# A change to a kernel

A Trainium2 kernel in Tile for eight cores. Each change is traced through the code before it is run; then its result is given, and at the end why.

## The inputs

From the reference program:

~~~python
kernel_name = 'mk_flamingo_gated_d2_seqx_r4_c39691'
~~~

The reference program's inputs, by name, type and shape, before any split over the cores:

~~~text
x: bfloat16 [2, 512, 1024]
ctx_4096: bfloat16 [2, 1024, 1024]
g_xattn: bfloat16 [2]
g_ffn: bfloat16 [2]
L0_xattn_x1_scale: bfloat16 [1]
L0_xattn_x1_zp: bfloat16 [1]
L0_xattn_x2_scale: bfloat16 [1]
L0_xattn_x2_zp: bfloat16 [1]
L0_ffn_W_org: bfloat16 [1024, 1024]
L0_ffn_lora_down: bfloat16 [8, 1024, 64]
L0_ffn_lora_up: bfloat16 [8, 64, 1024]
L0_ffn_lora_keys: bfloat16 [8, 128]
L0_ffn_Wq: bfloat16 [128, 1024]
L1_xattn_Wq: bfloat16 [1024, 1024]
L1_xattn_Wk: bfloat16 [1024, 256]
L1_xattn_Wv: bfloat16 [1024, 256]
L1_xattn_Wo: bfloat16 [1024, 1024]
L1_ffn_gate_w: bfloat16 [1025, 3]
L1_ffn_gate_b: bfloat16 [3]
L1_ffn_w1: bfloat16 [3, 1024, 1024]
L1_ffn_b1: bfloat16 [3, 1024]
L1_ffn_w2: bfloat16 [3, 1024, 1024]
L1_ffn_b2: bfloat16 [3, 1024]
~~~

## The kernel

This version passes the check below.

~~~python
import contextlib
import math
import numpy as np
import concourse.bass as bass
import concourse.tile as tile
from concourse import mybir
from concourse.libnrt import PhysicalAddress, get_dma_mask_from_physical, logical_to_physical_core_id
from concourse.kernels.custom_comms import subchip_allgather
from concourse.kernels.custom_comms.operand import DstId, remote_transfer
F32 = mybir.dt.float32
BF = mybir.dt.bfloat16
U8 = mybir.dt.uint8
I32 = mybir.dt.int32
AF = mybir.ActivationFunctionType
ALU = mybir.AluOpType
AX = mybir.AxisListType
PSUM = bass.MemoryType.PSUM
GROUPS = [list(range(8))]
N_ARMS = subchip_allgather.NODE * (1 if subchip_allgather.plan(4, 0) == subchip_allgather.plan(4, 1) else 4)
D = 1024
KT = 8
HD = 32
VL = int(512 * 0.3)
SHIFT = 66.0
SUM_LO = 1e-30
SUM_HI = 1e32
CH = 256
IN_FLIGHT = 4
def to_rank0(lg, node):
    src, dst = (logical_to_physical_core_id(c, node, trn_type="TRN2") for c in (lg, lg - lg % 8))
    return dst, get_dma_mask_from_physical(src, dst)
def input_shard_spec():
    return {
        "x": ("core_a", ("core_b", "hbm"), None),
        "ctx_4096": ("core_a", None, None),
        "L0_ffn_W_org": (("core_a", "core_b", "hbm"), None),
    }
def kernel(tc, ins, outs):
    nc = tc.nc
    out = outs[0]
    S, V, A, P, T = nc.sync, nc.vector, nc.scalar, nc.gpsimd, nc.tensor
    ident_np = np.eye(128, dtype=np.float32)
    tab = np.zeros((8, 128, 18), np.float32)
    for r in range(8):
        row = (r % 4) * 128 + np.arange(128)
        for R in range(8):
            tab[r, :, R] = float(R // 4 == r // 4)
            tab[r, :, 8 + R] = float(R == 4 * (r // 4))
        tab[r, :, 16] = (row < VL) / (VL * 1024.0)
        tab[r, :, 17] = (row >= VL) / ((512 - VL) * 1024.0)
    ident_d = nc.inline_tensor(ident_np, name="ident_np")
    tab_d = nc.inline_tensor(tab.reshape(8 * 128, 18), name="tab_np")
    ENG = mybir.EngineType
    with contextlib.ExitStack() as es:
        cp = es.enter_context(tc.tile_pool(name="cp", bufs=1))
        xp = es.enter_context(tc.tile_pool(name="xp", bufs=2))
        sp = es.enter_context(tc.tile_pool(name="sp", bufs=2))
        ap_ = es.enter_context(tc.tile_pool(name="attn", bufs=2))
        p1 = es.enter_context(tc.tile_pool(name="p1", bufs=2, space=PSUM))
        phase = contextlib.ExitStack()
        gp = phase.enter_context(tc.tile_pool(name="pa", bufs=6, space=PSUM))
        def bank(name, shape=(128, 512), dtype=F32):
            return gp.tile(list(shape), dtype, name=name, tag="g")
        es.enter_context(tc.manual_schedule(engines={ENG.PE, ENG.DVE, ENG.Activation, ENG.Pool, ENG.SP}))
        pidt = nc.tensor.partition_id()
        kk = (pidt % 4) * 2
        flight = []
        slots = [cp.tile([128, KT * D], BF, name=f"slot{i}") if i not in (4, 5, 6) else None for i in range(8)]
        w2all = cp.tile([128, 3, KT * D], BF, name="w2all")
        for i in range(3):
            slots[4 + i] = w2all[:, i]
        def wide(i):
            return slots[i][:, :].rearrange("p (k n) -> p k n", k=KT)
        def ld(dst, src, gate=True):
            d = S.dma_start(out=dst, in_=src)
            if gate:
                if len(flight) >= IN_FLIGHT:
                    tc.add_manual_dep(
                        d.ins, flight[-IN_FLIGHT].ins.name,
                        mybir.DependencyInfo(mybir.DependencyClass.Sync, mybir.DependencyReason.DATA),
                        reason="bounded loads in flight")
                flight.append(d)
            return d
        def load_w(slot, ap, interleaved, step=2):
            t = wide(slot)
            if interleaved:
                v = ap.rearrange("(n p k) c -> p n k c", n=2, k=4)
                for n in range(2):
                    for k in range(0, 4, step):
                        ld(t[:, 4 * n + k:4 * n + k + step, :], v[:, n, k:k + step])
            else:
                v = ap.rearrange("(k p) c -> p k c", p=128)
                for k in range(0, KT, 2):
                    ld(t[:, k:k + 2, :], v[:, k:k + 2])
            return t
        early = slots[0]
        craw = wide(1)
        q2 = wide(2)
        early2 = slots[3]
        wkv = early[:, 0:4096].rearrange("p (a k n) -> p a k n", a=2, k=KT)
        cT = early[:, 4096:6144].rearrange("p (k n) -> p k n", k=KT)
        lwq = early[:, 6144:7168]
        wTf = early[:, 7168:8192]
        wT = wTf.rearrange("p (k n) -> p k n", k=KT)
        q2u = early2[:, 0:4096].bitcast(U8).rearrange("p (k n) -> p k n", k=KT)
        wo_raw = early2[:, 4096:5120]
        kvo = early2[:, 5120:6144]
        q1b = early2[:, 6144:7168]
        q1u = early2[:, 7168:7680].bitcast(U8)
        sc_bf = cp.tile([128, 8], BF, name="sc_bf")
        x_bf = cp.tile([128, D], BF, name="x_bf")
        def ld_scale(eng, i, nm):
            eng.dma_start(out=sc_bf[:, 4 + i:5 + i], in_=ins[nm][None, :].to_broadcast([128, 1]))
        ld(x_bf[:], ins["x"][0])
        ld_scale(A, 2, "L0_xattn_x2_scale")
        ld_scale(A, 3, "L0_xattn_x2_zp")
        ld_scale(A, 0, "L0_xattn_x1_scale")
        ld_scale(S, 1, "L0_xattn_x1_zp")
        ident = cp.tile([128, 128], BF, name="ident")
        P.dma_start(out=ident[:], in_=ident_d[:, :])
        tabs = cp.tile([128, 18], F32, name="tabs")
        same_b, first_b, vtm = tabs[:, 0:8], tabs[:, 8:16], tabs[:, 16:18]
        pidg = nc.gpsimd.partition_id()
        P.dma_start(out=tabs[:], in_=tab_d[bass.ds(pidg * 128, 128), :])
        cv = ins["ctx_4096"][0].rearrange("(k p) n -> p k n", p=128)
        for k in range(KT):
            ld(craw[:, k, :], cv[:, k])
            if k == 5:
                for i, nm in enumerate(("g_xattn", "g_ffn")):
                    ld(sc_bf[:, 2 * i:2 * i + 2], ins[nm][None, :].to_broadcast([128, 2]), gate=False)
        ld(wo_raw[:], ins["L0_ffn_W_org"][:, :])
        for a, nm in enumerate(("L1_xattn_Wk", "L1_xattn_Wv")):
            for k in range(0, KT, 4):
                ld(wkv[:, a, k:k + 4], ins[nm].rearrange("(k p) n -> p k n", p=128)[:, k:k + 4])
        identf = cp.tile([128, 128], F32, name="identf")
        lkeys = cp.tile([8, 128], BF, name="lkeys")
        ld(lkeys[:], ins["L0_ffn_lora_keys"][:, :], gate=False)
        ld(lwq[:], ins["L0_ffn_Wq"][:, :])
        ld(identf[:], ident_d[:, :])
        wTall = slots[4].rearrange("p (r f) -> p r f", r=8)
        lora = slots[5].rearrange("p (a k n) -> p a k n", a=2, k=KT)
        ldv = ins["L0_ffn_lora_down"].rearrange("e (n p k) r -> p n e (k r)", n=2, k=4)
        ldn = lora[:, 0].rearrange("p k n -> p (k n)").rearrange("p (n e k r) -> p n e k r", n=2, e=8, k=4)
        for n in range(2):
            for e in range(0, 8, 4):
                ld(ldn[:, n, e:e + 4].rearrange("p e k r -> p e (k r)"), ldv[:, n, e:e + 4])
        lupv = ins["L0_ffn_lora_up"].rearrange("e r n -> (e r) n").rearrange("(j p) n -> p j n", p=128)
        lup = lora[:, 1].rearrange("p k n -> p (k n)").rearrange("p (j n) -> p j n", j=4)
        for j in range(4):
            ld(lup[:, j], lupv[:, j])
        wq = load_w(6, ins["L1_xattn_Wq"], True, 1)
        gw_bf = cp.tile([128, KT, 3], BF, name="gw_bf")
        ld(gw_bf[:].rearrange("p (n k) c -> p n (k c)", n=2),
           ins["L1_ffn_gate_w"][0:D, :].rearrange("(n p k) c -> p n (k c)", n=2, k=4), gate=False)
        gwl = cp.tile([128, 6], BF, name="gwl")
        ld(gwl[:, 0:3], ins["L1_ffn_gate_w"][D:D + 1, :].to_broadcast([128, 3]), gate=False)
        ld(gwl[:, 3:6], ins["L1_ffn_gate_b"][None, :].to_broadcast([128, 3]), gate=False)
        b1r = cp.tile([24, 128], BF, name="b1r")
        ld(b1r[:], ins["L1_ffn_b1"].rearrange("e (k p) -> (e k) p", p=128), gate=False)
        K2 = [cp.tile([128, D], BF, name=f"K2_{u}") for u in range(4)]
        V2 = cp.tile([128, KT, 8, HD + 1], BF, name="V2")
        m4z = [cp.tile([128, 4, 128], BF, name=f"m4z{u}") for u in range(4)]
        Q2 = [cp.tile([128, 4, 128], BF, name=f"Q2_{u}") for u in range(4)]
        Qm = [cp.tile([128, 4, 128], BF, name=f"Qm_{u}") for u in range(4)]
        ones_bf = cp.tile([128, 128], BF, name="ones_bf")
        ones_f = cp.tile([128, 128], F32, name="ones_f")
        eps = cp.tile([128, 1], F32, name="eps")
        pay = cp.tile([8, 2, 8], F32, name="pay")
        junk = x_bf
        V.memset(m4z[0][:], 0.0)
        V.memset(ones_bf[:], 1.0)
        V.memset(eps[:], 1e-5)
        V.memset(pay[:], 0.0)
        V.memset(ones_f[:], 1.0)
        for u in range(1, 4):
            V.memset(m4z[u][:], 0.0)
        for u in range(2):
            for i in range(2):
                V.memset(Q2[u][64 * i + 32:64 * i + 64], 0.0)
        kvs = cp.tile([128, 4, 1024], BF, name="kvs")
        plall = cp.tile([8, 8, 8], F32, name="plall")
        early_cc = contextlib.ExitStack()
        cc = early_cc.enter_context(tc.collective(
            replica_groups=GROUPS, shared_outs=[wTall, kvs[:], plall[:]], sems=3, stream="early"))
        sem_w, sem_kv, sem_s = cc.sems
        for i in range(2):
            P.memset(K2[0][64 * i + 32:64 * i + 64, :], 1.0)
        warm = bank("warm")
        def keep_warm(n):
            for _ in range(n):
                T.matmul(warm[:], lhsT=ones_bf[:], rhs=m4z[0][:].rearrange("p j q -> p (j q)"), start=True, stop=True)
        keep_warm(13)
        def halves(t):
            return [t[:, 0:512], t[:, 512:D]]
        def bn(src, st, i):
            V.bn_stats(st[:, i, :], src[i])
        def stats_end(st):
            mv = sp.tile([128, 2], F32, name="mv")
            V.bn_aggr(mv[:], st[:])
            rstd = sp.tile([128, 1], F32, name="rstd")
            A.activation(rstd[:], mv[:, 1:2], AF.Abs_reciprocal_sqrt, bias=eps[:])
            return mv, rstd
        def neg_mean(mv, rstd):
            nmr = sp.tile([128, 1], F32, name="nmr")
            V.tensor_scalar(nmr[:], mv[:, 0:1], rstd[:], -1.0, ALU.mult, ALU.mult)
            return nmr
        def normalise(src, mv, rstd, nmr):
            h = xp.tile([128, D], BF, name="h")
            V.tensor_scalar(h[:, 0:512], src[0], mv[:, 0:1], rstd[:], ALU.subtract, ALU.mult)
            A.activation(h[:, 512:D], src[1], AF.Identity, scale=rstd[:], bias=nmr[:])
            return h
        def layer_norm(ps, st=None):
            if st is None:
                st = sp.tile([128, 2, 6], F32, name="st")
                bn(ps, st, 0)
            bn(ps, st, 1)
            mv, rstd = stats_end(st)
            nmr = neg_mean(mv, rstd)
            return normalise(ps, mv, rstd, nmr), rstd, nmr
        def keep(ps):
            xt = xp.tile([128, D], F32, name="xres")
            for n in range(2):
                A.copy(xt[:, n * 512:(n + 1) * 512], ps[n])
            return xt
        def stir(t, n):
            if t is None:
                t = p1.tile([128, 512], F32, name="stir", tag="b1")
            for _ in range(n):
                T.matmul(t[:, 320:448], lhsT=ones_bf[:], rhs=ident[:], start=True, stop=True)
        def s_logits():
            pl = p1.tile([1, 8], F32, name="pl", tag="b1")
            for k in range(KT):
                T.matmul(pl[:], lhsT=hs[:, k:k + 1], rhs=Gm[:, k, :], start=k == 0, stop=k == KT - 1)
            V.tensor_copy(pay[0:1, 0, :], pl[:])
        def transpose_h(h, scale=None, between=None):
            hT = xp.tile([128, KT, 128], BF, name="hT")
            for n in range(2):
                pt = bank("pt", (128, 4, 128), BF)
                for k in range(4):
                    T.transpose(pt[:, k, :], h[:, n * 512 + k:(n + 1) * 512:4], ident[:])
                dst = hT[:, 4 * n:4 * n + 4, :]
                if n == 1 and between is not None:
                    between()
                if n == 0:
                    V.tensor_copy(dst, pt[:]) if scale is None else V.tensor_scalar(dst, pt[:], scale, None, ALU.mult)
                else:
                    A.copy(dst, pt[:]) if scale is None else A.activation(dst, pt[:], AF.Copy, scale=scale)
            return hT
        st = sp.tile([128, 2, 6], F32, name="st")
        bn(halves(x_bf), st, 0)
        bn(halves(x_bf), st, 1)
        sc = cp.tile([128, 8], F32, name="sc")
        rs = cp.tile([128, 2], F32, name="rs")
        V.tensor_copy(sc[:, 6:8], sc_bf[:, 6:8])
        V.reciprocal(rs[:, 1:2], sc[:, 6:7])
        def quant(k, eng):
            if eng is A:
                A.activation(q2u[:, k, :], craw[:, k, :], AF.Identity, scale=rs[:, 1:2], bias=sc[:, 7:8])
            else:
                P.tensor_scalar(q2u[:, k, :], craw[:, k, :], rs[:, 1:2], sc[:, 7:8], ALU.mult, ALU.add)
        def center(k):
            V.tensor_scalar(q2[:, k, :], q2u[:, k, :], sc[:, 7:8], None, ALU.subtract)
        mv, rstd = stats_end(st)
        quant(0, A)
        quant(1, P)
        V.tensor_copy(sc[:, 4:6], sc_bf[:, 4:6])
        V.reciprocal(rs[:, 0:1], sc[:, 4:5])
        nmr = neg_mean(mv, rstd)
        qa = sp.tile([128, 2], F32, name="qa")
        V.tensor_scalar(qa[:, 0:1], rstd[:], rs[:, 0:1], None, ALU.mult)
        V.tensor_scalar(qa[:, 1:2], nmr[:], rs[:, 0:1], sc[:, 5:6], ALU.mult, ALU.add)
        V.tensor_scalar(q1u[:], x_bf[:], qa[:, 0:1], qa[:, 1:2], ALU.mult, ALU.add)
        V.tensor_scalar(q1b[:], q1u[:], sc[:, 5:6], None, ALU.subtract)
        q1T = xp.tile([128, KT, 128], BF, name="hT")
        keep_warm(4)
        pts = []
        for n in range(2):
            pts.append(bank("pt", (128, 4, 128), BF))
            for k in range(4):
                T.transpose(pts[n][:, k, :], q1b[:, n * 512 + k * 128:n * 512 + (k + 1) * 128], ident[:])
        keep_warm(2)
        quant(2, A)
        quant(3, P)
        center(0)
        V.tensor_copy(q1T[:, 0:4, :], pts[0][:])
        A.copy(q1T[:, 4:8, :], pts[1][:])
        center(1)
        quant(4, A)
        quant(5, P)
        center(2)
        center(3)
        V.tensor_copy(sc[:, 0:4], sc_bf[:, 0:4])
        tg = cp.tile([128, 4], F32, name="tg")
        quant(6, A)
        quant(7, P)
        for i in range(2):
            P.memset(K2[1][64 * i + 32:64 * i + 64, :], 1.0)
        A.activation(tg[:], sc[:, 0:4], AF.Tanh)
        ps_a = [bank("ps_a")[:] for _ in range(2)]
        def g1(k):
            for n in range(2):
                T.matmul(ps_a[n], lhsT=q1T[:, k, :], rhs=q2[:, k, n * 512:(n + 1) * 512],
                         start=k == 0, stop=k == KT - 1)
        def own_keys(t):
            pt = p1.tile([128, KT, 128], BF, name="pt", tag="b1")
            for k in range(KT):
                T.transpose(pt[:, k, :], craw[:, bass.ds(kk + t, 1), k * 128:(k + 1) * 128].rearrange("p a n -> p (a n)"), ident[:])
            A.copy(cT[:, :, t * 128:(t + 1) * 128], pt[:])
        center(4)
        g1(0)
        g1(1)
        pt = p1.tile([128, KT, 128], BF, name="pt", tag="b1")
        for n in range(2):
            for k in range(4):
                T.transpose(pt[:, 4 * n + k, :], wo_raw[:, n * 512 + k:(n + 1) * 512:4], ident[:])
        A.copy(wT[:], pt[:])
        inc_w = cc.remote_dma_broadcast_einops(wTall, wTf, remote_sem=sem_w, repeat="R p f -> S p R f")
        cc.wait_inc(sem_w, inc_w, acquire=[wTall])
        own_keys(0)
        center(5)
        for k in range(2, 5):
            g1(k)
        own_keys(1)
        center(6)
        center(7)
        for k in range(5, 8):
            g1(k)
        c1 = cp.tile([128, 1], F32, name="c1")
        V.tensor_scalar(c1[:], tg[:, 0:1], sc[:, 4:5], sc[:, 6:7], ALU.mult, ALU.mult)
        x1 = xp.tile([128, D], F32, name="xres")
        st = sp.tile([128, 2, 6], F32, name="st")
        for n in range(2):
            s = slice(n * 512, (n + 1) * 512)
            V.scalar_tensor_tensor(x1[:, s], ps_a[n], c1[:], x_bf[:, s], ALU.mult, ALU.add)
        bn(halves(x1), st, 0)
        bn(halves(x1), st, 1)
        wTv = wTall.rearrange("p r (k o) -> p r k o", k=KT)
        for i in range(2):
            P.memset(K2[2][64 * i + 32:64 * i + 64, :], 1.0)
        pk = p1.tile([128, 8], BF, name="pk", tag="b1")
        T.transpose(pk[:], lkeys[:], ident[0:8, 0:8])
        kT = cp.tile([128, 8], BF, name="kT")
        A.copy(kT[:], pk[:])
        ps_kv = [bank("ps_kv") for _ in range(2)]
        def own_k(g):
            for k in range(KT):
                T.matmul(ps_kv[0][:, g * 256:(g + 1) * 256], lhsT=wkv[:, 0, k, g * 128:(g + 1) * 128],
                         rhs=cT[:, k, :], start=k == 0, stop=k == KT - 1)
        def own_v(t):
            for k in range(KT):
                T.matmul(ps_kv[1][:, t * 256:(t + 1) * 256], lhsT=cT[:, k, t * 128:(t + 1) * 128],
                         rhs=wkv[:, 1, k, :], start=k == 0, stop=k == KT - 1)
        own_k(0)
        pg = p1.tile([128, KT, 8], F32, name="pg", tag="b1")
        for n in range(2):
            for k in range(4):
                T.matmul(pg[:, 4 * n + k, :], lhsT=lwq[:, n * 512 + k:(n + 1) * 512:4], rhs=kT[:], start=True, stop=True)
        Gm = cp.tile([128, KT, 8], F32, name="Gm")
        A.activation(Gm[:], pg[:], AF.Copy, scale=1.0 / (512.0 * math.sqrt(128.0)))
        mv, rstd = stats_end(st)
        own_k(1)
        A.copy(kvo[:, 0:512], ps_kv[0][:])
        own_v(0)
        nmr = neg_mean(mv, rstd)
        h1 = normalise(halves(x1), mv, rstd, nmr)
        phs = p1.tile([128, KT], F32, name="phs", tag="b1")
        for n in range(2):
            for k in range(4):
                T.matmul(phs[:, 4 * n + k:4 * n + k + 1], lhsT=h1[:, n * 512 + k:(n + 1) * 512:4], rhs=ones_bf[:, 0:1],
                         start=True, stop=True)
        hs = sp.tile([128, KT], F32, name="hs")
        V.tensor_copy(hs[:], phs[:])
        h1T = transpose_h(h1, tg[:, 2:3], s_logits)
        inc_s = cc.remote_dma_broadcast_einops(plall[:], pay[:, 0, :], remote_sem=sem_s, repeat="R p f -> S p R f")
        cc.wait_inc(sem_s, inc_s, acquire=[plall[:]])
        for i in range(2):
            P.memset(K2[3][64 * i + 32:64 * i + 64, :], 1.0)
        P.memset(V2[:, :, :, HD:HD + 1], 1.0)
        for u in range(2, 4):
            for i in range(2):
                V.memset(Q2[u][64 * i + 32:64 * i + 64], 0.0)
        x1h = cp.tile([128, 2, D], BF, name="x1h")
        P.tensor_copy(x1h[:, 0], x1[:])
        P.tensor_tensor(x1h[:, 1], x1[:], x1h[:, 0], ALU.subtract)
        wqp = wide(7)
        def permute_q(k, eng):
            for g in range(2):
                eng.tensor_copy(
                    wqp[:, k, g * 512:(g + 1) * 512].rearrange("p (j l d) -> p j l d", j=4, l=4),
                    wq[:, k, g * 512:(g + 1) * 512].rearrange("p (l j d) -> p j l d", j=4, l=4),
                )
        for k in range(4):
            permute_q(k, P)
        ps_b = [bank("ps_b")[:] for _ in range(2)]
        for n in range(2):
            for k in range(KT):
                T.matmul(ps_b[n], lhsT=h1T[:, k, :], rhs=wTv[:, 4 * n:4 * n + 4, k, :],
                         start=k == 0, stop=False)
        pd = [bank("pd", (128, 2, 128)) for _ in range(2)]
        for j in (0, 2, 1, 3):
            if j == 1:
                pc = p1.tile([128, 64], F32, name="pc", tag="b1")
                T.matmul(pc[:], lhsT=ones_f[0:1, :], rhs=plall[0:1].rearrange("p r f -> p (r f)"), start=True, stop=True)
            for n in range(2):
                for k in range(4):
                    for e in range(2):
                        T.matmul(pd[j % 2][64 * e:64 * e + 64, j // 2, :], lhsT=ldn[:, n, 2 * j + e, k, :], rhs=h1T[:, 4 * n + k, :],
                                 start=n + k == 0, stop=n + k == 4)
        own_v(1)
        for n in range(2):
            for t in range(2):
                T.matmul(ps_b[n], lhsT=ident[:], rhs=x1h[:, t, n * 512:(n + 1) * 512], start=False, stop=False)
        lg = sp.tile([128, 8, 8], F32, name="lg")
        V.tensor_tensor(lg[:], pc[:].rearrange("p (r e) -> p e r", e=8), same_b[:, None, :].to_broadcast([128, 8, 8]), ALU.mult)
        ls = sp.tile([128, 8], F32, name="ls")
        V.reduce_sum(ls[:], lg[:], axis=AX.X)
        nmx = sp.tile([128, 1], F32, name="nmx")
        V.tensor_reduce(nmx[:], ls[:], AX.X, ALU.max, negate=True)
        ce = sp.tile([128, 8], F32, name="ce")
        cs = sp.tile([128, 1], F32, name="cs")
        A.activation(ce[:], ls[:], AF.Exp, bias=nmx[:], accum_out=cs[:])
        cr = sp.tile([128, 1], F32, name="cr")
        V.reciprocal(cr[:], cs[:])
        cf = sp.tile([128, 4], F32, name="cf")
        for hh in range(2):
            q = slice(64 * hh, 64 * hh + 64)
            V.tensor_scalar(cf[q, :], ce[q, hh:8:2], cr[q, :], None, ALU.mult)
        hlT = cp.tile([128, 4, 128], BF, name="hlT")
        for j in range(4):
            if j % 2:
                A.activation(hlT[:, j, :], pd[1][:, j // 2, :], AF.Copy, scale=cf[:, j:j + 1])
            else:
                V.tensor_scalar(hlT[:, j, :], pd[0][:, j // 2, :], cf[:, j:j + 1], None, ALU.mult)
        A.copy(kvo[:, 512:1024], ps_kv[1][:])
        for arm in tc.SwitchCoreId([mybir.EngineType.Pool], n=N_ARMS):
            me = subchip_allgather.plan(4, arm.node_id_4 & 1)[arm.pa.phys]
            cc.remote_dma_fused([
                remote_transfer(
                    dst_ids=[DstId(rid=PhysicalAddress.from_phys(w.dst).rid, pnc=PhysicalAddress.from_phys(w.dst).pnc)],
                    dma_engine_mask=w.engines, remote_sem=sem_kv.sem, src=kvo, dst=kvs[:, me.rank, :])
                for w in me.writes])
        cc.wait_inc(sem_kv, 16, acquire=[kvs[:]])
        early_cc.close()
        for n in range(2):
            for j in range(4):
                T.matmul(ps_b[n], lhsT=hlT[:, j, :], rhs=lup[:, j, n * 512:(n + 1) * 512],
                         start=False, stop=j == 3)
        wo = load_w(0, ins["L1_xattn_Wo"], False)
        w1 = [load_w(1 + e, ins["L1_ffn_w1"][e], True) for e in range(3)]
        w2 = [load_w(4 + e, ins["L1_ffn_w2"][e], False) for e in range(2)]
        def put_k(u, cpy):
            g, a = u // 2, u % 2
            for i in range(2):
                cpy(K2[u][64 * i:64 * i + HD, :].rearrange("p (r c) -> p r c", r=4),
                    kvs[64 * i + 32 * a:64 * i + 32 * a + HD, :, g * 256:(g + 1) * 256])
        def put_v(r4, cpy):
            cpy(V2[:, 2 * r4:2 * r4 + 2].rearrange("p t v c -> p (t v) c")[:, :, 0:HD],
                kvs[:, r4, 512:1024].rearrange("p (x d) -> p x d", d=HD))
        permute_q(4, V)
        permute_q(5, V)
        st = sp.tile([128, 2, 6], F32, name="st")
        bn(ps_b, st, 0)
        stir(None, 36)
        h2, _, _ = layer_norm(ps_b, st)
        put_k(0, P.tensor_copy)
        for r4 in range(4):
            put_v(r4, P.tensor_copy)
        for u in range(1, 4):
            put_k(u, P.tensor_copy)
        h2T = transpose_h(h2)
        permute_q(6, V)
        permute_q(7, V)
        x2 = keep(ps_b)
        x2h = x1h
        def PT(i):
            return wide(7)[:, i % 4].rearrange("p (i c) -> p i c", i=2)
        P.tensor_copy(x2h[:, 0], x2[:])
        P.tensor_tensor(x2h[:, 1], x2[:], x2h[:, 0], ALU.subtract)
        def q_part(pq, g, k0, k1):
            for k in range(k0, k1):
                for j in range(4):
                    T.matmul(pq[:, j, :], lhsT=wqp[:, k, g * 512 + j * 128:g * 512 + (j + 1) * 128], rhs=h2T[:, k, :],
                             start=k + j == 0, stop=k + j == KT + 2)
        def q_out(pq, g):
            A.activation(Q2[2 * g][0:32], pq[0:32], AF.Copy, scale=HD ** -0.5)
            A.activation(Q2[2 * g][64:96], pq[64:96], AF.Copy, scale=HD ** -0.5)
            for i in range(2):
                A.activation(Q2[2 * g + 1][64 * i:64 * i + 32], pq[64 * i + 32:64 * i + 64], AF.Copy, scale=HD ** -0.5)
        pq = [p1.tile([128, 4, 128], F32, name="pq", tag="b1") for _ in range(2)]
        q_part(pq[0], 0, 0, KT)
        q_out(pq[0], 0)
        phase.close()
        phase = contextlib.ExitStack()
        p2 = phase.enter_context(tc.tile_pool(name="p2", bufs=2, space=PSUM, reuse_waits="tile"))
        pm = phase.enter_context(tc.tile_pool(name="pm", bufs=2, space=PSUM, reuse_waits="tile"))
        nms = [cp.tile([128, 4, 2], F32, name=f"nm{u}") for u in range(4)]
        sums = cp.tile([128, 4, 8], F32, name="sums")
        def row_max(u, j, wide_ps=False):
            if wide_ps:
                pw = p2.tile([128, 2, 512], F32, name="psmw", tag="b2")
                ps = [pw[:, i, :] for i in range(2)]
            else:
                ps = [pm.tile([128, 512], F32, name="psm", tag="m1")[:] for _ in range(2)]
            for i in range(2):
                T.matmul(ps[i], lhsT=Q2[u][64 * i:64 * i + 64, j, :],
                         rhs=K2[u][64 * i:64 * i + 64].rearrange("p (r c) -> p r c", r=4)[:, :, 0:128],
                         start=True, stop=True)
            for i in range(2):
                V.tensor_reduce(nms[u][:, j, i:i + 1], ps[i], AX.X, ALU.max, negate=True)
        def put_max_rows(u, shift):
            V.tensor_scalar(m4z[u][:, :, 32:128:64], nms[u][:], shift, None, ALU.add)
        def put_max(u):
            pt = p1.tile([128, 4, 128], F32, name="ptm", tag="b1")
            for j in range(4):
                T.matmul(pt[:, j, :], lhsT=m4z[u][:, j, :], rhs=ident[:], start=True, stop=True)
            V.tensor_tensor(Qm[u][:], pt[:], Q2[u][:], ALU.add)
        korder = (0, 1, 2, 3, 4, 6, 5, 7)
        def x2_part(ps_o, n):
            for t in range(2):
                T.matmul(ps_o[n], lhsT=ident[:], rhs=x2h[:, t, n * 512:(n + 1) * 512], start=t == 0, stop=False)
        def wo_part(ps_o, OT, ks, ns=(0, 1)):
            for n in ns:
                for k in ks:
                    T.matmul(ps_o[n], lhsT=OT[:, k, :], rhs=wo[:, k, n * 512:(n + 1) * 512],
                             start=False, stop=k == 7)
        def put_o(OT, u, Ou):
            pto = p1.tile([128, 2, 128], BF, name="pto", tag="b1")
            for i in range(2):
                T.transpose(pto[:, i, :], Ou[:, 4 * i:4 * i + 4, :].rearrange("p j d -> p (j d)"), ident[:])
            k0 = 4 * (u // 2) + u % 2
            V.tensor_copy(OT[:, k0:k0 + 3:2, :], pto[:])
        def divide(u, po):
            V.tensor_copy(sums[:, u, :], po[:, :, HD])
            rc = sp.tile([128, 8], F32, name="rc")
            V.reciprocal(rc[:], sums[:, u, :])
            V.tensor_scalar(rc[:], rc[:], tg[:, 1:2], None, ALU.mult)
            Ou = ap_.tile([128, 8, HD], BF, name="Ou", bufs=2)
            V.tensor_tensor(Ou[:], po[:, :, 0:HD], rc[:, :, None].to_broadcast([128, 8, HD]), ALU.mult)
            return Ou
        okr = sp.tile([128, 2], F32, name="okr")
        okf = sp.tile([128, 2], BF, name="okf")
        def flags():
            V.tensor_reduce(okr[:, 0:1], sums[:].rearrange("p u x -> p (u x)"), AX.X, ALU.min)
            V.tensor_reduce(okr[:, 1:2], sums[:].rearrange("p u x -> p (u x)"), AX.X, ALU.max)
            V.tensor_scalar(okf[:, 0:1], okr[:, 0:1], SUM_LO, None, ALU.is_ge)
            V.tensor_scalar(okf[:, 1:2], okr[:, 1:2], SUM_HI, None, ALU.is_le)
            pok = p1.tile([1, 2], F32, name="pok", tag="b1")
            T.matmul(pok[:], lhsT=ones_bf[:, 0:1], rhs=okf[:], start=True, stop=True)
            V.reduce_sum(pay[0:1, 1, 5:6], pok[:], axis=AX.X)
        def attention():
            OT = xp.tile([128, KT, 128], BF, name="hT")
            hot = p2.tile([128, 2, 512], F32, name="psJ", tag="b2")
            def heat(t, n):
                for _ in range(n):
                    T.matmul(t[:, 0, :], lhsT=ones_bf[:], rhs=Q2[0][:].rearrange("p j q -> p (j q)"), start=True, stop=True)
            for j in range(4):
                row_max(0, j, j % 2 == 1)
                if j > 1:
                    heat(hot, 3)
                if j < 2:
                    q_part(pq[1], 1, 4 * j, 4 * j + 4)
                if j == 1:
                    q_out(pq[1], 1)
                    w2.append(load_w(6, ins["L1_ffn_w2"][2], False))
            heat(hot, 2)
            put_max_rows(0, -SHIFT)
            put_max(0)
            heat(hot, 3)
            warm2 = p1.tile([128, 1, 512], F32, name="warm2", tag="b1")
            warm3 = None
            pts, po, Ous, spare = {}, {}, {}, {}
            ps_o = None
            def scores(u, kt):
                ps = p2.tile([128, 2, 512], F32, name="psS", tag="b2")
                for i in range(2):
                    T.matmul(ps[:, i, :], lhsT=K2[u][64 * i:64 * i + 64, kt * 128:(kt + 1) * 128],
                             rhs=Qm[u][64 * i:64 * i + 64].rearrange("p j q -> p (j q)"), start=True, stop=True)
                pts[u, kt] = PT(8 * u + kt)
                A.activation(pts[u, kt], ps[:], AF.Exp)
            def pv(u, kt):
                if kt == 0:
                    pot = p1.tile([128, 512], F32, name="po", tag="b1")
                    spare[u] = pot[:, 264:512]
                    po[u] = pot[:, 0:8 * (HD + 1)].rearrange("p (x d) -> p x d", d=HD + 1)
                for i in range(2):
                    for j in range(4):
                        T.matmul(po[u][:, 4 * i + j, :], lhsT=pts[u, kt][:, i, j * 128:(j + 1) * 128],
                                 rhs=V2[:, kt, 4 * (u // 2) + u % 2 + 2 * i, :], start=kt + i + j == 0,
                                 stop=kt + i + j == KT + 3)
                if u < 2 and kt < KT - 1:
                    T.matmul(spare[u], lhsT=ones_bf[:], rhs=Q2[0][:].rearrange("p j q -> p (j q)")[:, 0:248], start=False, stop=False)
                if kt == KT - 1:
                    Ous[u] = divide(u, po[u])
            seq = [(u, kt) for u in range(4) for kt in range(KT)]
            when = (0, 2, 3, 5, 6, 8, 10, 12, 14, 16, 18, 20)
            for ix, (u, kt) in enumerate(seq):
                scores(u, kt)
                if u < 3 and kt == (7 if u == 0 else 6):
                    put_max(u + 1)
                if ix < 2:
                    heat(warm2, 1)
                if ix in when:
                    m = when.index(ix)
                    row_max(m // 4 + 1, m % 4)
                if ix > 1:
                    pv(*seq[ix - 2])
                if kt == 3 and u > 0:
                    put_o(OT, u - 1, Ous[u - 1])
                if u < 3 and kt == (6 if u == 0 else 5):
                    put_max_rows(u + 1, -SHIFT)
                if ix == 21:
                    ps_o = [pm.tile([128, 512], F32, name="ps_o", tag="m1")[:] for _ in range(2)]
                if ix in (21, 22):
                    x2_part(ps_o, ix - 21)
                if 23 <= ix < 27:
                    wo_part(ps_o, OT, korder[2 * (ix % 2):2 * (ix % 2) + 2], ((ix - 23) // 2,))
                if ix in (28, 29):
                    wo_part(ps_o, OT, korder[4:6], (ix - 28,))
            pv(*seq[-2])
            pv(*seq[-1])
            warm3 = p2.tile([128, 2, 512], F32, name="warm3", tag="b2")
            heat(warm3, 5)
            put_o(OT, 3, Ous[3])
            heat(warm3, 2)
            wo_part(ps_o, OT, korder[6:8])
            heat(warm3, 10)
            return ps_o
        def attention_true_max(ps_o):
            OT = xp.tile([128, KT, 128], BF, name="hT")
            for u in range(4):
                for j in range(4):
                    for i in range(2):
                        ps = p2.tile([128, D], F32, name="psM", tag="b2")
                        for n in range(2):
                            T.matmul(ps[:, n * 512:(n + 1) * 512], lhsT=Q2[u][64 * i:64 * i + 64, j, :],
                                     rhs=K2[u][64 * i:64 * i + 64, n * 512:(n + 1) * 512], start=True, stop=True)
                        V.tensor_reduce(nms[u][:, j, i:i + 1], ps[:], AX.X, ALU.max, negate=True)
                put_max_rows(u, 0.0)
                put_max(u)
                pot = [p1.tile([128, 512], F32, name="poT", tag="b1") for _ in range(2)]
                for kt in range(KT):
                    ps = p2.tile([128, 2, 512], F32, name="psS", tag="b2")
                    for i in range(2):
                        T.matmul(ps[:, i, :], lhsT=K2[u][64 * i:64 * i + 64, kt * 128:(kt + 1) * 128],
                                 rhs=Qm[u][64 * i:64 * i + 64].rearrange("p j q -> p (j q)"), start=True, stop=True)
                    pt = PT(kt)
                    A.activation(pt, ps[:], AF.Exp)
                    for i in range(2):
                        T.matmul(pot[i][0:HD + 1, :], lhsT=V2[:, kt, 4 * (u // 2) + u % 2 + 2 * i, :], rhs=pt[:, i, :],
                                 start=kt == 0, stop=kt == KT - 1)
                oT = wide(7)[:, 6:8, :].rearrange("p a c -> p (a c)").bitcast(F32).rearrange("p (i c) -> p i c", i=2)
                for i in range(2):
                    V.tensor_copy(oT[0:HD + 1, i, :], pot[i][0:HD + 1, :])
                pob = p1.tile([128, 512], F32, name="po", tag="b1")
                pob = pob[:, 0:8 * (HD + 1)].rearrange("p (x d) -> p x d", d=HD + 1)
                for i in range(2):
                    for j in range(4):
                        T.transpose(pob[:, 4 * i + j, :], oT[0:HD + 1, i, j * 128:(j + 1) * 128], identf[0:HD + 1, 0:HD + 1])
                put_o(OT, u, divide(u, pob))
            for n in range(2):
                x2_part(ps_o, n)
            wo_part(ps_o, OT, korder)
        ps_o = attention()
        h3 = xp.tile([128, D], BF, name="h")
        h3T = xp.tile([128, KT, 128], BF, name="hT")
        x3 = xp.tile([128, D], F32, name="xres")
        s3 = cp.tile([128, 2], F32, name="s3")
        gwlf = cp.tile([128, 6], F32, name="gwlf")
        V.tensor_copy(gwlf[:], gwl[:])
        b1f = cp.tile([128, 24], F32, name="b1f")
        acts = cp.tile([128, 3, KT, 128], BF, name="acts")
        w2v = w2all[:].rearrange("p e (k n) -> p e k n", k=KT)
        ofin = cp.tile([128, D], BF, name="ofin")
        ov = out.rearrange("b (r p) n -> p (b r) n", p=128)
        b2 = kvs[0:1].rearrange("p r c -> p (r c)")[:, 0:3 * D].rearrange("p (e n) -> p e n", e=3)
        ld(b2, ins["L1_ffn_b2"].rearrange("(a e) n -> a e n", a=1), gate=False)
        gall = cp.tile([8, 8, 8], F32, name="gall")
        oall = wide(7)
        cuts = (0, 512, 768, D)
        oparts = [oall[:, :, a:b] for a, b in zip(cuts, cuts[1:])]
        fns = (AF.Tanh, AF.Gelu, AF.Silu)
        def norm3(ps_o):
            st = sp.tile([128, 2, 6], F32, name="st")
            bn(ps_o, st, 0)
            bn(ps_o, st, 1)
            mv, rstd = stats_end(st)
            V.tensor_scalar(s3[:, 1:2], mv[:, 0:1], rstd[:], -1.0, ALU.mult, ALU.mult)
            V.tensor_scalar(h3[:, 0:512], ps_o[0], mv[:, 0:1], rstd[:], ALU.subtract, ALU.mult)
            A.activation(h3[:, 512:D], ps_o[1], AF.Identity, scale=rstd[:], bias=s3[:, 1:2])
            V.tensor_copy(s3[:, 0:1], rstd[:])
        def transpose3():
            for n in range(2):
                pt = p1.tile([128, 4, 128], BF, name="pt", tag="b1")
                for k in range(4):
                    T.transpose(pt[:, k, :], h3[:, n * 512 + k:(n + 1) * 512:4], ident[:])
                (A.copy, V.tensor_copy)[n](h3T[:, 4 * n:4 * n + 4, :], pt[:])
        def late(stream):
            return tc.collective(replica_groups=GROUPS, shared_outs=[gall[:]] + oparts, sems=1 + len(oparts), stream=stream)
        rsum = sp.tile([128, 1], F32, name="rsum")
        ok_f = sp.tile([1, 1], F32, name="ok_f")
        oki = sp.tile([1, 1], I32, name="oki")
        def to_experts(ps_o):
            norm3(ps_o)
            transpose3()
            flags()
            A.activation(junk[:], h3[:], AF.Abs, accum_out=rsum[:])
            for n in range(2):
                A.copy(x3[:, n * 512:(n + 1) * 512], ps_o[n])
        def experts(cc, again):
            pgl = p1.tile([128, 4], F32, name="pgl", tag="b1")
            for k in range(KT):
                T.matmul(pgl[:, 0:3], lhsT=h3T[:, k, :], rhs=gw_bf[:, k, :], start=k == 0, stop=k == KT - 1)
            glg = sp.tile([128, 3], F32, name="glg")
            V.tensor_tensor(glg[:], pgl[:, 0:3], gwlf[:, 3:6], ALU.add)
            V.tensor_copy(pay[0:1, 1, 2:5], glg[0:1, :])
            pb = p1.tile([128, 24], BF, name="pb", tag="b1")
            T.transpose(pb[:], b1r[:], ident[0:24, 0:24])
            V.tensor_copy(b1f[:], pb[:])
            def up(e, fh, between=None):
                pp = bank("pp", (128, 4, 128))
                for f4 in range(4):
                    f = 4 * fh + f4
                    if f4 == 2 and between is not None:
                        between()
                    for k in range(KT):
                        T.matmul(pp[:, f4, :], lhsT=w1[e][:, k, f * 128:(f + 1) * 128], rhs=h3T[:, k, :],
                                 start=k == 0, stop=k == KT - 1)
                return e, fh, pp
            def act(e, fh, pp):
                for f4 in range(4):
                    f = 4 * fh + f4
                    A.activation(acts[:, e, f, :], pp[:, f4, :], fns[e], bias=b1f[:, 8 * e + f:8 * e + f + 1])
            def strengths():
                pst = p1.tile([1, 2], F32, name="pst", tag="b1")
                T.matmul(pst[:], lhsT=rsum[:], rhs=vtm, start=True, stop=True)
                V.tensor_copy(pay[0:1, 1, 0:2], pst[:])
            act(*up(0, 0, strengths))
            inc = cc.remote_dma_broadcast_einops(gall[:], pay[:, 1, :], remote_sem=cc.sems[0], repeat="R p f -> S p R f")
            cc.wait_inc(cc.sems[0], inc, acquire=[gall[:]])
            pgb = p1.tile([128, 512], F32, name="pgb", tag="b1")
            act(*up(0, 1, lambda: T.matmul(pgb[:, 0:64], lhsT=ones_f[0:1, :], rhs=gall[0:1].rearrange("p r f -> p (r f)"),
                                           start=True, stop=True)))
            up10 = up(1, 0)
            gv = pgb[:, 0:64].rearrange("p (r f) -> p f r", f=8)
            gb = sp.tile([128, 5, 8], F32, name="gb")
            V.tensor_tensor(gb[:, 0:2], gv[:, 0:2], same_b[:, None, :].to_broadcast([128, 2, 8]), ALU.mult)
            V.tensor_tensor(gb[:, 2:5], gv[:, 2:5], first_b[:, None, :].to_broadcast([128, 3, 8]), ALU.mult)
            vts = sp.tile([128, 5], F32, name="vts")
            V.reduce_sum(vts[:], gb[:], axis=AX.X)
            rat = sp.tile([128, 1], F32, name="rat")
            V.tensor_scalar(rat[:], vts[:, 0:1], 1e-8, None, ALU.add)
            V.reciprocal(rat[:], rat[:])
            V.tensor_tensor(rat[:], rat[:], vts[:, 1:2], ALU.mult)
            LG = sp.tile([128, 2, 3], F32, name="LG")
            V.scalar_tensor_tensor(LG[:, 0, :], gwlf[:, 0:3], rat[:], glg[:], ALU.mult, ALU.add)
            V.scalar_tensor_tensor(LG[:, 1, :], gwlf[:, 0:3], rat[:], vts[:, 2:5], ALU.mult, ALU.add)
            gt = sp.tile([128, 3], F32, name="gt")
            V.tensor_tensor(gt[:, 0:1], LG[:, 1, 0:1], LG[:, 1, 1:2], ALU.is_ge)
            V.tensor_tensor(gt[:, 1:2], LG[:, 1, 0:1], LG[:, 1, 2:3], ALU.is_ge)
            V.tensor_tensor(gt[:, 2:3], LG[:, 1, 1:2], LG[:, 1, 2:3], ALU.is_ge)
            rk = sp.tile([128, 3], F32, name="rk")
            V.scalar_tensor_tensor(rk[:, 0:1], gt[:, 0:1], -1.0, gt[:, 1:2], ALU.mult, ALU.subtract)
            V.tensor_scalar(rk[:, 0:1], rk[:, 0:1], 2.0, None, ALU.add)
            V.scalar_tensor_tensor(rk[:, 1:2], gt[:, 0:1], 1.0, gt[:, 2:3], ALU.add, ALU.subtract)
            V.tensor_tensor(rk[:, 2:3], gt[:, 1:2], gt[:, 2:3], ALU.add)
            eq = sp.tile([1, 2, 3], F32, name="eq")
            for r in range(2):
                V.tensor_scalar(eq[:, r, :], rk[0:1, :], float(r), None, ALU.is_equal)
            top = sp.tile([1, 2], I32, name="top")
            V.scalar_tensor_tensor(eq[:, :, 0], eq[:, :, 2], 2.0, eq[:, :, 1], ALU.mult, ALU.add)
            V.tensor_scalar(top[:], eq[:, :, 0], 2.0, None, ALU.min)
            nmx2 = sp.tile([128, 1], F32, name="nmx2")
            V.tensor_reduce(nmx2[:], LG[:, 0, :], AX.X, ALU.max, negate=True)
            gs = sp.tile([128, 3], F32, name="gs")
            gsum = sp.tile([128, 1], F32, name="gsum")
            A.activation(gs[:], LG[:, 0, :], AF.Exp, bias=nmx2[:], accum_out=gsum[:])
            gr = sp.tile([128, 1], F32, name="gr")
            V.reciprocal(gr[:], gsum[:])
            V.tensor_scalar(gs[:], gs[:], gr[:], None, ALU.mult)
            v1 = sp.tile([128, 1], F32, name="v1")
            V.tensor_reduce(v1[:], gs[:], AX.X, ALU.max)
            t1 = sp.tile([128, 4], F32, name="t1")
            V.tensor_tensor(t1[:, 0:1], gs[:, 0:1], gs[:, 1:2], ALU.min)
            V.tensor_tensor(t1[:, 1:2], gs[:, 0:1], gs[:, 1:2], ALU.max)
            V.tensor_tensor(t1[:, 2:3], t1[:, 1:2], gs[:, 2:3], ALU.min)
            V.tensor_tensor(t1[:, 3:4], t1[:, 0:1], t1[:, 2:3], ALU.max)
            den = sp.tile([128, 1], F32, name="den")
            V.scalar_tensor_tensor(den[:], v1[:], 1e-8, t1[:, 3:4], ALU.add, ALU.add)
            V.reciprocal(den[:], den[:])
            V.tensor_tensor(den[:], den[:], tg[:, 3:4], ALU.mult)
            wv = sp.tile([128, 2], F32, name="wv")
            V.tensor_tensor(wv[:, 0:1], v1[:], den[:], ALU.mult)
            V.tensor_tensor(wv[:, 1:2], t1[:, 3:4], den[:], ALU.mult)
            V.reduce_sum(ok_f[:], gv[0:1, 5, :], axis=AX.X)
            V.tensor_copy(oki[:], ok_f[:])
            act(*up10)
            act(*up(1, 1))
            act(*up(2, 0))
            act(*up(2, 1))
            chosen = [nc.values_load(top[:, r:r + 1], engines=(ENG.PE,), min_val=0, max_val=2) for r in range(2)]
            for c in range(len(cuts) - 1):
                s = slice(cuts[c], cuts[c + 1])
                pf = [bank("pf", (128, cuts[c + 1] - cuts[c])) for _ in range(2)]
                for r in range(2):
                    T.matmul(pf[r][:], lhsT=ones_bf[0:1, :], rhs=b2[:, bass.ds(chosen[r], 1), s].rearrange("p e n -> p (e n)"),
                             start=True, stop=False)
                    for k in range(KT):
                        T.matmul(pf[r][:], lhsT=acts[:, bass.ds(chosen[r], 1), k, :].rearrange("p e t -> p (e t)"),
                                 rhs=w2v[:, bass.ds(chosen[r], 1), k, s].rearrange("p e n -> p (e n)"),
                                 start=False, stop=k == KT - 1)
                part = sp.tile([128, 512], F32, name="part")[:, 0:cuts[c + 1] - cuts[c]]
                V.scalar_tensor_tensor(part, pf[0][:], wv[:, 0:1], x3[:, s], ALU.mult, ALU.add)
                V.scalar_tensor_tensor(ofin[:, s], pf[1][:], wv[:, 1:2], part, ALU.mult, ALU.add)
                if again:
                    inc = cc.remote_dma_broadcast_einops(oparts[c], ofin[:, s], remote_sem=cc.sems[1 + c], repeat="R p f -> S p R f")
                    cc.wait_inc(cc.sems[1 + c], inc, acquire=[oparts[c]])
                    S.dma_start(out=ov[:, :, s], in_=oparts[c])
                    continue
                sem = cc.sems[1 + c]
                for arm in tc.SwitchCoreId([ENG.Pool], n=N_ARMS):
                    rank = arm.logical % 8
                    dst, mask = to_rank0(arm.logical, arm.node_id_4)
                    to = PhysicalAddress.from_phys(dst)
                    cc.remote_dma_fused([
                        remote_transfer(dst_ids=[DstId(rid=to.rid, pnc=to.pnc)], dma_engine_mask=mask, remote_sem=sem.sem,
                                        src=ofin[:, s], dst=oall[:, rank, s])])
                    if rank == 0:
                        total = sum(bin(to_rank0(arm.logical + r, arm.node_id_4)[1]).count("1") for r in range(8))
                        cc.wait_inc(sem, total, acquire=[oall[:, :, s]])
                S.dma_start(out=ov[:, :, s], in_=oall[:, :, s])
        to_experts(ps_o)
        phase.close()
        phase = contextlib.ExitStack()
        gp = phase.enter_context(tc.tile_pool(name="pc", bufs=6, space=PSUM, reuse_waits="tile"))
        with late("late") as cc:
            experts(cc, False)
        phase.close()
        n_ok = nc.values_load(oki[:], min_val=0, max_val=8 * 256)
        with tc.If(n_ok < 8 * 256):
            with contextlib.ExitStack() as phase:
                p2 = phase.enter_context(tc.tile_pool(name="p2r", bufs=2, space=PSUM))
                pm = phase.enter_context(tc.tile_pool(name="pmr", bufs=2, space=PSUM))
                ps_o = [pm.tile([128, 512], F32, name="ps_o", tag="m1")[:] for _ in range(2)]
                attention_true_max(ps_o)
                to_experts(ps_o)
            with contextlib.ExitStack() as phase:
                gp = phase.enter_context(tc.tile_pool(name="pcr", bufs=6, space=PSUM))
                with late("again") as cc:
                    experts(cc, True)
~~~

## The check

Each version is built for the chip and then run in the instruction-level simulator with its race detector on. The run must end, and the outputs must be finite and agree with the reference within bounds. A version can fail by a data race, a semaphore race, a deadlock, NaN or inf, wrong values, a read of memory that it has not written, or a refusal by the build. The simulator fills memory that was never written with NaN and refuses most reads of bytes that still belong to an earlier tile. Tile gives a tile its slot at its first write; tiles of one tag take their slots in the order in which the code first writes them, while other ready work may be reordered; a deadlock over slots is found when the kernel is built. The race detector takes semaphore waits and drains, with what follows from them, as order. Queue order serves between TensorE's matmuls and transposes, except in the row-tile case below; on another engine it does not order a compute instruction's write after an earlier compute instruction's read, whatever the distance. It also counts as data races, when nothing orders them, two engines on one PSUM bank and 32-partition quadrant, reads included; two matmuls from different row tiles of one tiling mode into one bank and quadrant; and two Pool instructions in which different Q7 cores both read or both write the same 16 partitions, the cores being counted from each operand's start partition. A wait on an engine's compute instruction covers its earlier compute instructions. Most reads of SBUF or PSUM bytes last written under another tensor's name are refused, padding included.

## Change 1, to the kernel above

~~~diff
--- before.py
+++ after.py
@@ -482,10 +482,13 @@
                     T.matmul(pq[:, j, :], lhsT=wqp[:, k, g * 512 + j * 128:g * 512 + (j + 1) * 128], rhs=h2T[:, k, :],
                              start=k + j == 0, stop=k + j == KT + 2)
         def q_out(pq, g):
-            A.activation(Q2[2 * g][0:32], pq[0:32], AF.Copy, scale=HD ** -0.5)
-            A.activation(Q2[2 * g][64:96], pq[64:96], AF.Copy, scale=HD ** -0.5)
             for i in range(2):
-                A.activation(Q2[2 * g + 1][64 * i:64 * i + 32], pq[64 * i + 32:64 * i + 64], AF.Copy, scale=HD ** -0.5)
+                for x in range(2):
+                    dst, src = Q2[2 * g + x][64 * i:64 * i + 32], pq[64 * i + 32 * x:64 * i + 32 * x + 32]
+                    if g == 0:
+                        A.activation(dst, src, AF.Copy, scale=HD ** -0.5)
+                    else:
+                        V.tensor_scalar(dst, src, HD ** -0.5, None, ALU.mult)
         pq = [p1.tile([128, 4, 128], F32, name="pq", tag="b1") for _ in range(2)]
         q_part(pq[0], 0, 0, KT)
         q_out(pq[0], 0)
@@ -495,18 +498,14 @@
         pm = phase.enter_context(tc.tile_pool(name="pm", bufs=2, space=PSUM, reuse_waits="tile"))
         nms = [cp.tile([128, 4, 2], F32, name=f"nm{u}") for u in range(4)]
         sums = cp.tile([128, 4, 8], F32, name="sums")
-        def row_max(u, j, wide_ps=False):
-            if wide_ps:
-                pw = p2.tile([128, 2, 512], F32, name="psmw", tag="b2")
-                ps = [pw[:, i, :] for i in range(2)]
-            else:
-                ps = [pm.tile([128, 512], F32, name="psm", tag="m1")[:] for _ in range(2)]
-            for i in range(2):
-                T.matmul(ps[i], lhsT=Q2[u][64 * i:64 * i + 64, j, :],
-                         rhs=K2[u][64 * i:64 * i + 64].rearrange("p (r c) -> p r c", r=4)[:, :, 0:128],
+        def row_max(u, h):
+            ps = pm.tile([128, 4, 128], F32, name="psm", tag="m1")
+            for x in range(4):
+                j, i = 2 * h + x // 2, x % 2
+                T.matmul(ps[:, x, :], lhsT=Q2[u][64 * i:64 * i + 64, j, :],
+                         rhs=K2[u][64 * i:64 * i + 64].rearrange("p (r c) -> p r c", r=4)[:, :, 0:32],
                          start=True, stop=True)
-            for i in range(2):
-                V.tensor_reduce(nms[u][:, j, i:i + 1], ps[i], AX.X, ALU.max, negate=True)
+            V.tensor_reduce(nms[u][:, 2 * h:2 * h + 2, :].rearrange("p j i -> p (j i)"), ps[:], AX.X, ALU.max, negate=True)
         def put_max_rows(u, shift):
             V.tensor_scalar(m4z[u][:, :, 32:128:64], nms[u][:], shift, None, ALU.add)
         def put_max(u):
@@ -553,20 +552,14 @@
             def heat(t, n):
                 for _ in range(n):
                     T.matmul(t[:, 0, :], lhsT=ones_bf[:], rhs=Q2[0][:].rearrange("p j q -> p (j q)"), start=True, stop=True)
-            for j in range(4):
-                row_max(0, j, j % 2 == 1)
-                if j > 1:
-                    heat(hot, 3)
-                if j < 2:
-                    q_part(pq[1], 1, 4 * j, 4 * j + 4)
-                if j == 1:
-                    q_out(pq[1], 1)
-                    w2.append(load_w(6, ins["L1_ffn_w2"][2], False))
-            heat(hot, 2)
+            for j in range(2):
+                row_max(0, j)
+            q_part(pq[1], 1, 0, 5)
             put_max_rows(0, -SHIFT)
             put_max(0)
-            heat(hot, 3)
-            warm2 = p1.tile([128, 1, 512], F32, name="warm2", tag="b1")
+            q_part(pq[1], 1, 5, 8)
+            q_out(pq[1], 1)
+            w2.append(load_w(6, ins["L1_ffn_w2"][2], False))
             warm3 = None
             pts, po, Ous, spare = {}, {}, {}, {}
             ps_o = None
@@ -592,21 +585,19 @@
                 if kt == KT - 1:
                     Ous[u] = divide(u, po[u])
             seq = [(u, kt) for u in range(4) for kt in range(KT)]
-            when = (0, 2, 3, 5, 6, 8, 10, 12, 14, 16, 18, 20)
+            when = (1, 3, 9, 11, 13, 15)
             for ix, (u, kt) in enumerate(seq):
                 scores(u, kt)
-                if u < 3 and kt == (7 if u == 0 else 6):
+                if u < 3 and kt == 6:
                     put_max(u + 1)
-                if ix < 2:
-                    heat(warm2, 1)
                 if ix in when:
                     m = when.index(ix)
-                    row_max(m // 4 + 1, m % 4)
+                    row_max(m // 2 + 1, m % 2)
                 if ix > 1:
                     pv(*seq[ix - 2])
                 if kt == 3 and u > 0:
                     put_o(OT, u - 1, Ous[u - 1])
-                if u < 3 and kt == (6 if u == 0 else 5):
+                if u < 3 and kt == 5:
                     put_max_rows(u + 1, -SHIFT)
                 if ix == 21:
                     ps_o = [pm.tile([128, 512], F32, name="ps_o", tag="m1")[:] for _ in range(2)]
~~~

### Trace

1. Hunks, in order.
   - `q_out`: for `g == 0` four ScalarE copies as before, in another order. For `g == 1` four `V.tensor_scalar` from PSUM `pq[1]` into `Q2[2]` and `Q2[3]`.
   - `row_max(u, h)`: one `psm` tile `[128, 4, 128]` F32, tag `m1`. It takes four matmuls of 128 columns over 32 keys per 256 block, then one reduce into four `nms` entries. The wide branch in tag `b2` goes.
   - Start of `attention`: two `row_max(0, j)` calls, `q_part(pq[1], 1, 0, 5)`, `put_max_rows` and `put_max(0)`, then the rest of `q_part`, `q_out` and the `w2` load. The `heat` calls on `hot` and the `warm2` tile go.
   - Loop: `when` has six entries; `put_max` falls at kt 6 and `put_max_rows` at kt 5 for every u < 3.

2. `q_out`, indices. For i=0, x=0: `Q2[2g][0:32]` from `pq[0:32]`. For i=0, x=1: `Q2[2g+1][0:32]` from `pq[32:64]`. For i=1, x=0: `Q2[2g][64:96]` from `pq[64:96]`. For i=1, x=1: `Q2[2g+1][64:96]` from `pq[96:128]`. These are the four pairs of the removed lines.

   Is the VectorE form legal? There is one tensor input, from PSUM, with an immediate scalar and a bf16 output in SBUF. The Trainium skill's PSUM page allows VectorE to read PSUM, and the narrow-write rule concerns PSUM outputs only. Rows 32:64 and 96:128 of `Q2[2]` and `Q2[3]` are zeroed by the `V.memset` with `range(2, 4)`, and those bytes are disjoint from the new writes. Legal and initialised.

3. `q_part` split. The start flag is at `k + j == 0`, in the first call (k 0 to 4). The stop flag is at `k + j == KT + 2`, that is k=7, j=3, in the second call. Between them `put_max(0)` writes `ptm`. Does its `start=True` clear bits in the bank of `pq[1]`? `pq[1]` fills a whole bank (4*128*4 = 2048 bytes), and `ptm` is another live tile of tag `b1`, so it has the other bank. The accumulation survives.

4. Slots of `b1` (2). First writes run `pq[0]`, `pq[1]`, `ptm` (u 0), `po` 0, `ptm` 1, `po` 1.
   - `ptm` 0 needs the slot of `pq[0]`, whose last reader is `q_out(pq[0], 0)`, earlier in the code.
   - `po` 0 is first written at ix=2 and needs a slot from `pq[1]` or `ptm` 0. Both have finished readers by then: `q_out(pq[1], 1)` and the add in `put_max`.
   - `ptm` 1 at ix=6 takes the other one.
   - `po` 1 at ix=10 waits on the `Qm[1]` add or on the divide of `po` 0, which comes at ix=9 in `pv(0, 7)`.

   No cycle arises. `hot` is never written now, so it takes no slot of `b2`.

5. `when` by hand. ix=1 gives m=0, `row_max(1, 0)`; ix=3 gives `row_max(1, 1)`; `put_max_rows(1)` is at ix=5 and `put_max(1)` at ix=6. ix=9 and 11 serve u=2, with rows at ix=13. ix=13 and 15 serve u=3, with rows at ix=21. At ix=13 `row_max(3, 0)` comes before `put_max_rows(2)`, whose `nms[2]` was finished at ix=11. Every `nms[u]` is full before it is read. `scores(1, 0)` at ix=8 follows `put_max(1)`. Order holds.

6. `row_max` shapes. `lhsT` is `[64, 128]` and `rhs` is `[64, 4, 32]`, 128 columns, into `ps[:, x, :]`, which is `[128, 128]`. The reduce runs over `[128, 4, 128]` along X and gives four values. Entry x is j = 2h + x//2 and i = x % 2, and the flattened slice `nms[u][:, 2h:2h+2, :]` has the same order (j outer, i inner). The mapping agrees.

7. Does sampling 128 keys instead of 512 upset values? The shift need only be near the true maximum. `flags` compares the sums with `SUM_LO` and `SUM_HI`, and the `tc.If` branch recomputes with the true maximum through its own `p2` tiles, without `row_max`. No wrong value follows from this directly.

8. Banks of the four matmuls. `psm` is `[128, 4, 128]` F32, 4*128*4 = 2048 bytes per partition, exactly one bank. Run h=0, u=0:
   - x=0: i=0, operands on partitions 0 to 63, row tile 0, columns 0:128 of the bank.
   - x=1: i=1, operands on partitions 64 to 127, row tile 64, columns 128:256 of the same bank.
   - x=2: row tile 0, columns 256:384.
   - x=3: row tile 64, columns 384:512.

   Each output covers partitions 0 to 127, all four quadrants. So x=0 and x=1 are two TensorE writes from different row tiles of the 64-row mode into one bank and the same quadrants.

9. Does anything order them? Nothing stands between x=0 and x=1 but TensorE queue order, and the columns are disjoint, so there is no data dependency to wait on. The Trainium skill's PSUM page says different row tiles cannot access the same PSUM bank at the same time, that software must synchronise them, and that such a pair raised a collision when measured, silently giving wrong sums for very narrow outputs. The check says queue order serves between TensorE's matmuls and transposes "except in the row-tile case below" and names this case as a data race. Tile leaves two TensorE instructions to queue order, so no semaphore is put between them.

10. Comparison with the removed code. There `ps[i]` was a separate bank for each i: `pw[:, i, :]` is 512 F32, one bank each, and the narrow branch made two `psm` tiles. `scores` still writes `ps[:, i, :]` of a `[128, 2, 512]` tile, one bank per row tile. The new `psm` is the only place where the two row tiles meet in a bank. The x=1 to x=2 pair repeats it in the other direction.

11. Remaining places. `ps_o`, first written at ix=21 and ix=22, takes two `m1` slots after the last `psm` (ix=15) is reduced. The load into slot 6 comes after the last `permute_q` read of `wq`. Both close.

12. Weighing. The build should find slots and operands in order. In the simulator the first `row_max(0, 0)` issues matmuls from row tiles 0 and 64 into one bank with only queue order between them. That happens on every schedule, before any output is formed. The forecast is a data race reported at the `psm` matmuls.

Verdict before the run: it fails with a data race (chance of passing: 4 in 100).

### Result

The version failed with a data race.

~~~text
concourse.bass_interp.WorkerRaceCondition: Worker process crashed during simulation: 3 (exit code 1)
Worker 3 raised bass_rust.PsumBankConflict: PSUM bank conflict (core 2): PE WRITE(psm_1262) and the earlier PE WRITE(psm_1262) both use PSUM bank 6, partitions 0-31, and nothing orders them: the earlier instruction is PE instruction #595 and engine PE is only synchronized with PE instructions through #593. PSUM collision: two Tensor Engine matmuls from different row tiles (stationary operands at SBUF partitions 0 and 64, tiling mode 64x128) write the same PSUM bank quadrant (partitions 0-127 and 0-127) without ordering. The PE array runs different row tiles of one tiling mode concurrently; on  [cut]
Prior Instruction I-1263 :  PE Matmult wait:S[Pool_88]>=24 out=[dt.float32@psm_1262_set:[[512, 128], [1, 128]]] in=[dt.bfloat16@K2_0_178_set:[[1024, 64], [256, 4], [1, 32]], dt.bfloat16@Q2_0_187_set:[[512, 64], [1, 128]]] start_tensor_calc=True stop_tensor_calc=True tile_size=(64, 128) tile_position=(0, 0) ldweights=False  layer=timed_kernel
Current Instruction I-1264 :  PE Matmult wait:S[Pool_88]>=25 out=[dt.float32@psm_1262_set+128:[[512, 128], [1, 128]]] in=[dt.bfloat16@K2_0_178_set+65536:[[1024, 64], [256, 4], [1, 32]], dt.bfloat16@Q2_0_187_set+32768:[[512, 64], [1, 128]]] start_tensor_calc=True stop_tensor_calc=True tile_size=(64, 128) tile_position=(64, 0) ldweights=False  layer=timed_kernel
Prior Instruction Traceback:
File "kernel.py", line 654, in kernel
ps_o = attention()
File "kernel.py", line 556, in attention
row_max(0, j)
File "kernel.py", line 505, in row_max
T.matmul(ps[:, x, :], lhsT=Q2[u][64 * i:64 * i + 64, j, :],
~~~

## Trying a fix

Steps 8 and 9 found it. PE #595 (I-1264, position (64, 0)) writes psm_1262+128 in bank 6, where I-1263 at (0, 0) wrote; PE is synchronized only through #593. A repair can give each psm bank one row tile: let h select i, and x select j.

~~~diff
--- before.py
+++ after.py
@@ -502,9 +502,9 @@
             ps = pm.tile([128, 4, 128], F32, name="psm", tag="m1")
             for x in range(4):
-                j, i = 2 * h + x // 2, x % 2
+                j, i = x, h
                 T.matmul(ps[:, x, :], lhsT=Q2[u][64 * i:64 * i + 64, j, :],
                          rhs=K2[u][64 * i:64 * i + 64].rearrange("p (r c) -> p r c", r=4)[:, :, 0:32],
                          start=True, stop=True)
-            V.tensor_reduce(nms[u][:, 2 * h:2 * h + 2, :].rearrange("p j i -> p (j i)"), ps[:], AX.X, ALU.max, negate=True)
+            V.tensor_reduce(nms[u][:, :, h], ps[:], AX.X, ALU.max, negate=True)
         def put_max_rows(u, shift):
             V.tensor_scalar(m4z[u][:, :, 32:128:64], nms[u][:], shift, None, ALU.add)
~~~

All four matmuls of a psm tile now share one row tile, and the other row tile writes the next tile, in the other m1 slot; reuse waits for the reduce. Both calls together fill all eight nms entries before put_max_rows. The reduce now writes four values at a step of two, a plain access pattern. Slot counts are unchanged. The risk left is a later fault that the first race hid, such as the VectorE q_out or sampled maxima; both look sound. Chance of passing: 88 in 100.

The patched version passed the check.

The run confirms that the patch cures the fault: each `psm` bank now takes one row tile, with no order added. It gives up alternating row tiles within a call. Two `psm` tiles per call, one per `i`, would also serve. The try says "PE #595 (I-1264"; by the message #595 is the prior instruction, I-1263. The race detector found nothing in the VectorE `q_out`; the patched version was not run on a chip.

## Why change 1 failed

The deciding rule stands in the check and the Trainium skill's PSUM page: different row tiles of one tiling mode may not write one bank and quadrant unordered. Before the change, two `psm` tiles, or `pw[:, i, :]`, gave each `i` its own bank. A chip would be harmed: the page measured error 1004 at four or more fp32 columns, and these matmuls write 128 (this kernel not run on one).

The trace in hindsight. The forecast of a data race was right, and steps 8 and 9 decided it. Recounted and holding: the `q_out` index pairs, the `q_part` start and stop flags, the `when` trips at ix 1, 3, 9, 11, 13 and 15, and the `nms` order. The failing version got through the build, where a deadlock over slots would have been found, so step 4's finding of no cycle in `b1` holds. Its run stops at the first `row_max(0, j)`, so it settles nothing about the 128-key sample. The patched version still reads 32 keys per 256 block, in the same eight calls (two before the loop, six in it), and its outputs agreed with the reference within bounds.

To carry over. When matmuls from different row tiles of one tiling mode (here stationary operands at SBUF partitions 0 and 64) are packed into one PSUM tile, check that no bank and quadrant receives both row tiles unless a semaphore wait or an explicit drain orders them: disjoint columns and TensorE queue order do not separate them.
